# A change to a kernel

A Trainium2 kernel in raw Bass. Each change is traced through the code before it is run; then its result is given, and at the end why.

## The inputs

From the reference program:

~~~python
kernel_name = 'mk_xattn_ffn_d1_seqx_r8_1d647a'
~~~

The reference program's inputs, by name, type and shape:

~~~text
x: float32 [2, 512, 128]
ctx_1024: float32 [2, 77, 128]
L0_xattn_q_w: float32 [128, 128]
L0_xattn_q_b: float32 [128]
L0_xattn_k_w: float32 [128, 128]
L0_xattn_k_b: float32 [128]
L0_xattn_v_w: float32 [128, 128]
L0_xattn_v_b: float32 [128]
L0_xattn_o_w: float32 [128, 128]
L0_xattn_o_b: float32 [128]
L0_ffn_gate_w: float32 [8, 128]
L0_ffn_w_gate: float32 [8, 128, 176]
L0_ffn_w_up: float32 [8, 128, 176]
L0_ffn_w_down: float32 [8, 176, 128]
L0_ffn_sw_gate: float32 [128, 352]
L0_ffn_sw_up: float32 [128, 352]
L0_ffn_sw_down: float32 [352, 128]
~~~

## The kernel

This version passes the check below. Parts that the changes do not touch are left out, as marked.

~~~python
from contextlib import ExitStack
import numpy as np
import concourse.bass as bass
from concourse import mybir
F32 = mybir.dt.float32
F32R = mybir.dt.float32r
BF16 = mybir.dt.bfloat16
ALU = mybir.AluOpType
ACT = mybir.ActivationFunctionType
AX = mybir.AxisListType
P = 128
D = 128
NB = 2
S = 512
S_CTX = 77
WINDOW = 64
H = 16
DH = D // H
E = 8
F = 176
FS = 2 * F
HID = E * F + FS
NCH = -(-HID // P)
NEXP = E * F // P
NSH = NCH - NEXP
NARROW = FS - (NSH - 1) * P
assert NEXP * P == E * F
CW = 3 * P
GT = 4 * P
HALVES = [slice(0, GT // 2), slice(GT // 2, GT)]
LAST = 2 * NCH - 1
ORDER = [list(range(NCH)), [*range(NSH - 1), *range(NSH, NCH), NSH - 1]]
PIECES = [(0, 1), (1, 4), (4, E)]
RAW = 4
LN_EPS = 1e-5
TOP_SCALE = 2.5
TOP_EPS = 1e-20
MASKED = -1e30
TILES = [
# ... lines 40 to 48 left out
NT = len(TILES)
OB = 3
GROUPS = [[3, 4, 5, 6], [7, 0, 1, 2]]
ATT_ROWS = [128, 128, 64]
NPOS = 160
NQ = NB * NPOS
KEY2 = 128 - WINDOW
NK2 = S_CTX - KEY2
H2 = H // 2
R2 = H2 * NK2
STEPS = [(0, g) for g in range(4)] + [(1, g) for g in range(4)] + [(2, 0)]
def columns(**widths):
    at, found = 0, {}
    for name, w in widths.items():
        found[name] = (at, at + w)
        at += w
    return found, at
C1, C1_W = columns(ident=P, half=8, eps=1, thr=E * E)
C2, C2_W = columns(cos=NPOS, sin=NPOS, m16=H, m4=4, m8=H2, valid=1)
AW, AW_W = columns(ctxT=NB * S_CTX, kw=D, kws=D, bias=6, gw=E, vw=D, ctx2T=NB * R2, qw=D, qws=D, ow=D)
N_WARM = 10
AW_PARTS = [0, AW["vw"][0], AW["qw"][0], AW_W]
CB_W = P + S_CTX + NK2
def build(nc, x, x_turned, attw, c1, c2, cbf, wall, comb_rows, out):
    with ExitStack() as ctx:
        def sb(name, shape, dt=F32):
            return ctx.enter_context(nc.sbuf_tensor(name, shape, dt))
        def sem(name):
            return ctx.enter_context(nc.semaphore(name))
# ... lines 78 to 97 left out
        vpair = sb("vpair", [P, NB, H2, 2, DH + 1])
        v2 = sb("v2", [R2, NB, D])
        vbd2 = sb("vbd2", [R2, NB, 2, H2, DH + 1])
        smax = sb("smax", [P, 8, 4])
        smax2 = sb("smax2", [64, H])
        prob = sb("prob", [P, 8, 4, S_CTX])
        near = sb("near", [P, 8, 4, KEY2])
        far = sb("far", [P, 8, 4, NK2])
        prob2 = sb("prob2", [64, H, NK2])
        probT = sb("probT", [P, 2, 4 * P])
        rden = sb("rden", [P, 3, H])
        cn = sb("cn", [P, 3, D])
# ... lines 110 to 128 left out
        bank = [ctx.enter_context(nc.psum_tensor(f"bank{i}", [P, 512], F32)) for i in range(8)]
# ... lines 130 to 134 left out
        route_ps = (att[2], att[1])
        pT_ps = [att[2], att[0]]
        ctx_ps = [bank[4], att[1], att[2]]
        TC, PC = 256, 384
        ld_xf, ld_xa, ld_x7 = sem("ld_xf"), sem("ld_xa"), sem("ld_x7")
# ... lines 140 to 144 left out
        W_LOADS = [(0, 1), (1, 3), (3, 6), (6, 10), (10, NCH)]
# ... lines 146 to 157 left out
        scores_done, scores_read, prob_ready = sem("scores_done"), sem("scores_read"), sem("prob_ready")
        pT_done, pT_read, ctx_done = sem("pT_done"), sem("pT_read"), sem("ctx_done")
        cn_ready, cT_ps, cT_ready = sem("cn_ready"), sem("cT_ps"), sem("cT_ready")
        o_ps, x1_ready = sem("o_ps"), sem("x1_ready")
# ... lines 162 to 172 left out
        cc = {n: c1_sb[:, a:b] for n, (a, b) in C1.items()} | {n: c2_sb[:, a:b] for n, (a, b) in C2.items()}
        ident = cc["ident"]
        identb, mask01, mask2 = cb[:, 0:P], cb[:, P:P + S_CTX], cb[:, P + S_CTX:CB_W]
        nk = NB * S_CTX
        ob = xob[:, OB, :]
        def slots(a, b):
            off = int(a >= OB)
            return slice(a + off, b + off)
        def x_tile(t):
            return xob[:, t + int(t >= OB), :]
        def gate_bank(m):
            if m in (1, 3):
                return att[1]
            if m == EXP_UNIT:
                return att[1]
            return att[0] if m > NCH and (m - NCH) % 2 else gate_ps
        def chunk(m):
            return ORDER[m // NCH][m % NCH]
        def width(m):
            return NARROW if chunk(m) == NSH - 1 else P
        def is_expert(m):
            return chunk(m) >= NSH
        def scaled_before(m):
            return sum(is_expert(n) for n in range(m))
        def wait_scaled(engine, m):
            engine.wait_ge(scaled, scaled_before(m) + 1)
        def wait_hidden(engine, m):
            if is_expert(m):
                wait_scaled(engine, m)
            else:
                engine.wait_ge(prod_done, m + 1)
        def batches(t):
            return [(t, 0, P)] if t < 2 else [(0, 0, 32), (1, 32, 64)]
        block = ctx.enter_context(nc.Block())
        @block.sync
# ... lines 208 to 219 left out
            def load_spread(g):
                sp.wait_ge(combT_ready, g + 1)
                sp.dma_start(comb_rows[g], combT[:, g, :]).then_inc(comb_stored, 16)
                sp.wait_ge(comb_stored, 16 * (g + 1))
                for i, (a, b) in enumerate(PIECES):
                    if g == 1:
                        sp.wait_ge(scaled, b)
                    sp.dma_start(spread[:, a:b, :], comb_rows[g:g + 1, a:b, :].partition_broadcast(P)).then_inc(ld_spread[i], 16)
                if g == 1:
                    sp.wait_ge(scaled, NEXP)
                sp.dma_start(spread[:, E, :], comb_rows[g, :, None, :].to_broadcast([E, P // E, GT])).then_inc(ld_spread[-1], 16)
            def store(g, halves):
                for half in halves:
                    sp.wait_ge(y_ready, 2 * g + half + 1)
                    cols = slice(256 * half, 256 * half + 256)
                    sp.dma_start(out[:, g, cols], xrT[:, g, cols]).then_inc(stored, 16)
# ... lines 236 to 241 left out
        def _(pool):
            n_raw, n_var = [0], [3]
            def then(ins):
                n_raw[0] += 1
                ins.then_inc(pool_raw, 1)
                pool.wait_ge(pool_raw, n_raw[0])
            def make_rstd(a, b):
                n_var[0] += 1
                pool.wait_ge(var_ready, n_var[0])
                then(nc.gpsimd.tensor_scalar(rstd[:, a:b], mv[:, a:b, 1], LN_EPS, None, ALU.add))
                nc.gpsimd.tensor_tensor(rstd[:, a:b], rstd[:, a:b], cc["half"][:, 0:b - a], ALU.pow).then_inc(rstd_ready, 1)
            def weights_low(c):
                pool.wait_ge(w_hi_ready, c + 1)
                nc.gpsimd.tensor_tensor(w_lo[:, c, :], w[:, c, :], w_hi[:, c, :].bitcast(F32), ALU.subtract).then_inc(w_lo_ready, 1)
            def block_keys():
                pool.wait_ge(kT_ready, 1)
                keys_ = kT[:].rearrange("p (b k) -> p b k", b=NB)
                nc.gpsimd.tensor_tensor(kbd[:], keys_[:, :, None, :].to_broadcast([P, NB, 4, S_CTX]),
                                        cc["m4"][:, None, :, None].to_broadcast([P, NB, 4, S_CTX]), ALU.mult).then_inc(kbd_ready, 1)
            def block_last_keys():
                keys_ = kT[:].rearrange("p (b k) -> p b k", b=NB)[:, :, KEY2:S_CTX]
                nc.gpsimd.tensor_tensor(kbd2[:], keys_[:, :, None, :].to_broadcast([P, NB, H, NK2]),
                                        cc["m16"][:, None, :, None].to_broadcast([P, NB, H, NK2]), ALU.mult).then_inc(kbd_ready, 1)
            def block_last_values():
                pool.wait_ge(v_ready, 1)
                m8 = cc["m8"][0:R2, None, :]
                bd = vbd2[:].rearrange("r b j h d -> r (b j) h d")
                nc.gpsimd.tensor_copy(bd[:, :, :, DH], m8.to_broadcast([R2, 2 * NB, H2]))
                nc.gpsimd.tensor_tensor(bd[:, :, :, 0:DH], v2[:].rearrange("r b (j h d) -> r (b j) h d", j=2, h=H2),
                                        m8[:, :, :, None].to_broadcast([R2, 2 * NB, H2, DH]), ALU.mult).then_inc(v2_ready, 1)
            def scale_hidden(m):
                g, c = m // NCH, chunk(m)
                piece = [i for i, (a, b) in enumerate(PIECES + [(E, NEXP)]) if a <= c - NSH < b][0]
                pool.wait_ge(prod_done, m + 1)
                pool.wait_ge(ld_spread[piece], 16 * (g + 1))
                if m >= 4:
                    pool.wait_ge(hi_done, m - 3)
                    pool.wait_ge(lo_done, m - 3)
                nc.gpsimd.tensor_tensor(hid[:, m % 4, :], raw[:, m % RAW, :], spread[:, min(c - NSH, E), :],
                                        ALU.mult).then_inc(scaled, 1)
            def add_ob(a, b):
                nc.gpsimd.tensor_tensor(xob[:, slots(a, b), :], xob[:, slots(a, b), :], ob[:, None, :].to_broadcast([P, b - a, D]),
                                        ALU.add).then_inc(pool_added, 1)
# ... lines 285 to 318 left out
        def _(act):
# ... lines 320 to 324 left out
            def weights_high(c):
                if c in [a for a, _ in W_LOADS]:
                    act.wait_ge(ld_w[[a for a, _ in W_LOADS].index(c)], 16)
                nc.scalar.copy(w_hi[:, c, :], w[:, c, :]).then_inc(w_hi_ready, 1)
            def xT_high(g):
                act.wait_ge(xT_ps, g + 1)
                nc.scalar.copy(xT_hi[:, g, :], att[0][:, :]).then_inc(xT_hi_ready, 1)
            def xrT_copy():
                act.wait_ge(xrT_ps, 1)
                nc.scalar.copy(xrT[:, 1, :], att[2][:, :]).then_inc(xrT_ready, 1)
            def values():
                act.wait_ge(v_ps, 1)
                act.wait_ge(pair_blank, 1)
                nc.scalar.copy(v2[:], value_ps[0:R2, NB * D:2 * NB * D].rearrange("k (b d) -> k b d", b=NB))
                for e in range(2):
                    rows_ = slice(KEY2 * e, KEY2 * e + KEY2)
                    pairs = value_ps[rows_, 0:NB * D].rearrange("k (n e d) -> k n e d", e=2, d=DH)
                    last = nc.scalar.copy(vpair[rows_, :, :, e, 0:DH].rearrange("k b j d -> k (b j) d"), pairs[:, :, e, :])
                last.then_inc(v_ready, 1)
            def route_exp(g):
                act.wait_ge(logit_read, g + 1)
                nc.scalar.activation(lexp[:, g], lexp[:, g], ACT.Exp).then_inc(lexp_ready, 1)
            def combT_copy(g):
                act.wait_ge(combT_ps, g + 1)
                nc.scalar.copy(combT[:, g, :], turned_ps[g][0:E, :]).then_inc(combT_ready, 1)
            def attend_exp(steps):
                for s in steps:
                    act.wait_ge(scores_read, s + 1)
                    if s == 8:
                        nc.scalar.activation(prob2[:], prob2[:], ACT.Exp).then_inc(prob_ready, 1)
                        continue
                    nc.scalar.activation(near[:, s], prob[:, s, :, 0:KEY2], ACT.Exp).then_inc(prob_ready, 1)
                    if s % 2:
                        nc.scalar.activation(far[:, s - 1:s + 1], prob[:, s - 1:s + 1, :, KEY2:S_CTX], ACT.Exp).then_inc(far_ready, 1)
            def silu(m):
                wc = width(m)
                act.wait_ge(gate_done, m + 1)
                if m >= 3:
                    act.wait_ge(prod_done, m - 2)
                nc.scalar.activation(sg[0:wc, m % 3, :], gate_bank(m)[0:wc, :], ACT.Silu).then_inc(silu_done, 1)
            def hidden_high(m):
                wc = width(m)
                wait_hidden(act, m)
                if m >= 4:
                    act.wait_ge(down_done, m - 3)
                nc.scalar.copy(hid_hi[0:wc, m % 4, :], hid[0:wc, m % 4, :]).then_inc(hi_done, 1)
            def ctxT_copy(t):
                r = ATT_ROWS[t]
                act.wait_ge(cT_ps, t + 1)
                nc.scalar.activation(cT[:, t, 0:r], ctx_ps[t][:, TC:TC + r], ACT.Identity, bias=aw["bias"][:, 5:6]).then_inc(cT_ready, 1)
            def scale_rows(tiles, n):
                act.wait_ge(rstd_ready, n)
                for i, t in enumerate(tiles):
                    act.wait_ge(xn_centred, n + i)
                    nc.scalar.activation(xn[:, t, :], xn[:, t, :], ACT.Copy, scale=rstd[:, t:t + 1]).then_inc(xn_scaled, 1)
            def deviation(a, b, n):
                act.wait_ge(var_ready, n)
                nc.scalar.activation(sd[:, a:b], mv[:, a:b, 1], ACT.Sqrt, bias=cc["eps"]).then_inc(sd_ready, 1)
# ... lines 383 to 427 left out
                if m == NCH - 2:
                    scale_rows([0], 2)
                if m == 4:
                    values()
                if m == NCH:
                    xrT_copy()
            for h, cols in enumerate(HALVES):
                act.wait_ge(last_hid, h + 1)
                nc.scalar.copy(last_hid_hi[0:NARROW, cols], hid[0:NARROW, LAST % 4, cols]).then_inc(last_hi, 1)
            hidden_high(LAST - 1)
            act.wait_ge(y_ready, 4)
            act.dma_start(out[:, 1, HALVES[1]], xrT[:, 1, HALVES[1]]).then_inc(stored, 16)
        @block.vector
        def _(dve):
            n_raw, n_norm = [0], [0]
            def mark(ins):
                n_raw[0] += 1
                ins.then_inc(dve_raw, 1)
                return n_raw[0]
            def then(ins):
                dve.wait_ge(dve_raw, mark(ins))
            def norm_stats(tiles, at):
                for i, t in enumerate(tiles):
                    last = nc.vector.bn_stats(stats[:, at + i, :], x_tile(t))
                then(last)
                for i in range(len(tiles)):
                    last = nc.vector.bn_aggr(mv[:, at + i, :], stats[:, at + i, :])
                last.then_inc(var_ready, 1)
            def centre(tiles, n):
                dve.wait_ge(var_ready, n)
                for t in tiles:
                    nc.vector.tensor_scalar(xn[:, t, :], x_tile(t), mv[:, t, 0:1], None, ALU.subtract).then_inc(xn_centred, 1)
            def normalise(tiles, at):
                n_norm[0] += 1
                dve.wait_ge(sd_ready, n_norm[0])
                then(nc.vector.reciprocal(rstd[:, at:at + len(tiles)], sd[:, at:at + len(tiles)]))
                for i, t in enumerate(tiles):
                    last = nc.vector.tensor_scalar(xn[:, at + i, :], x_tile(t), mv[:, at + i, 0:1],
                                                   rstd[:, at + i:at + i + 1], ALU.subtract, ALU.mult)
                    if at < NT:
                        last.then_inc(xn_ready, 1)
                return last
            def add_ob(a, b):
                return nc.vector.tensor_tensor(xob[:, slots(a, b), :], xob[:, slots(a, b), :],
                                               ob[:, None, :].to_broadcast([P, b - a, D]), ALU.add)
            def xT_low(g):
                dve.wait_ge(xT_hi_ready, g + 1)
                nc.vector.tensor_tensor(xT_lo[:, g, :], att[0][:, :], xT_hi[:, g, :].bitcast(F32),
                                        ALU.subtract).then_inc(xT_lo_ready, 1)
            def route_parts(g):
                r = route_ps[g]
                per_token = lambda at: r[:, at:at + 4 * E].rearrange("p (t e) -> p t e", t=4)
                return {"logits": r[:, 0:8 * E].rearrange("p (t s e) -> p t e s", t=4, s=2), "lg": per_token(64),
                        "tsum": r[:, 96:100], "pairs": r[:, 128:384].rearrange("p (t e j) -> p t e j", t=4, e=E),
                        "flat": r[:, 128:384].rearrange("p (t f) -> p t f", t=4),
                        "rank": per_token(384), "sel": per_token(416)}
            def route_shift(g):
                ps = route_parts(g)
                dve.wait_ge(logit_ps, g + 1)
                then(nc.vector.tensor_reduce(ps["lg"], ps["logits"], AX.X, ALU.add))
                then(nc.vector.tensor_reduce(lmax[:, g, :], ps["lg"], AX.X, ALU.max))
                nc.vector.tensor_tensor(lexp[:, g], ps["lg"], lmax[:, g, :, None].to_broadcast([P, 4, E]),
                                        ALU.subtract).then_inc(logit_read, 1)
            def route_rank(g):
                ps = route_parts(g)
                then(nc.vector.tensor_copy(lg[:, g], ps["lg"]))
                then(nc.vector.tensor_tensor(ps["pairs"], ps["lg"][:, :, None, :].to_broadcast([P, 4, E, E]),
                                             lg[:, g, :, :, None].to_broadcast([P, 4, E, E]), ALU.subtract))
                then(nc.vector.tensor_tensor(ps["flat"], ps["flat"], cc["thr"][:, None, :].to_broadcast([P, 4, E * E]), ALU.is_ge))
                then(nc.vector.tensor_reduce(ps["rank"], ps["pairs"], AX.X, ALU.add))
            def route(g):
                ps = route_parts(g)
                dve.wait_ge(lexp_ready, g + 1)
                nc.vector.tensor_reduce(lsum[:, g, :], lexp[:, g], AX.X, ALU.add)
                then(nc.vector.scalar_tensor_tensor(out=ps["sel"], in0=ps["rank"], scalar=1.5, in1=lexp[:, g],
                                                    op0=ALU.is_lt, op1=ALU.mult))
                then(nc.vector.tensor_reduce(ps["tsum"], ps["sel"], AX.X, ALU.add))
                then(nc.vector.scalar_tensor_tensor(out=tsum[:, g, :], in0=lsum[:, g, :], scalar=TOP_EPS, in1=ps["tsum"],
                                                    op0=ALU.mult, op1=ALU.add))
                then(nc.vector.reciprocal(trec[:, g, :], tsum[:, g, :]))
                nc.vector.scalar_tensor_tensor(out=comb[:, g], in0=ps["sel"], scalar=TOP_SCALE,
                                               in1=trec[:, g, :, None].to_broadcast([P, 4, E]),
                                               op0=ALU.mult, op1=ALU.mult).then_inc(comb_ready, 1)
            def rope(dst, in1, in2, bias1, bias2, n):
                parts = lambda ap: ap.rearrange("p (b n) -> p b n", b=NB)
                cos, sin = (cc[k][:, None, 0:n].to_broadcast([P, NB, n]) for k in ("cos", "sin"))
                nc.vector.scalar_tensor_tensor(out=parts(dst), in0=parts(in1), scalar=bias1, in1=cos, op0=ALU.add, op1=ALU.mult)
                then(nc.vector.scalar_tensor_tensor(out=parts(in2), in0=parts(in2), scalar=bias2, in1=sin, op0=ALU.add, op1=ALU.mult))
                return nc.vector.tensor_tensor(dst, dst, in2, ALU.add)
            def keys():
                dve.wait_ge(k_ps, 1)
                dve.wait_ge(ld_c2, 16)
                rope(kT[:], att[1][:, 0:nk], att[1][:, nk:2 * nk], aw["bias"][:, 2:3], aw["bias"][:, 3:4], S_CTX).then_inc(kT_ready, 1)
            def queries():
                dve.wait_ge(q_ps, 1)
                rope(qT[:], down_ps[0][:, 0:NQ], att[0][:, 0:NQ], aw["bias"][:, 0:1], aw["bias"][:, 1:2], NPOS).then_inc(q_ready, 1)
            def softmax_max(s):
                dve.wait_ge(scores_done, 1 + [j for j, steps in enumerate(SCORES) if s in steps][0])
                if s < 8:
                    sc_ = scores_ps[s][:, 0:4 * S_CTX].rearrange("q (h k) -> q h k", h=4)
                    top, dst, shape = smax[:, s, :], prob[:, s], [P, 4, S_CTX]
                else:
                    sc_ = scores_ps[s][0:64, 0:H * NK2].rearrange("q (h k) -> q h k", h=H)
                    top, dst, shape = smax2[:], prob2[:], [64, H, NK2]
                then(nc.vector.tensor_reduce(top, sc_, AX.X, ALU.max))
                nc.vector.tensor_tensor(dst, sc_, top[:, :, None].to_broadcast(shape), ALU.subtract).then_inc(scores_read, 1)
            def probT_copy(p):
                dve.wait_ge(pT_done, p + 1)
                if p >= 2:
                    dve.wait_ge(ctx_done, p - 1)
                r, n = (P, 4 * P) if p % 3 < 2 else (R2, 2 * P if p == 2 else 3 * P)
                nc.vector.tensor_copy(probT[0:r, p % 2, 0:n], pT_ps[p % 2][0:r, 0:n]).then_inc(pT_read, 1)
            def ctx_norm(t):
                r = ATT_ROWS[t]
                dve.wait_ge(ctx_done, (3, 6, 7)[t])
                cv = ctx_ps[t][0:r, 0:H * (DH + 1)].rearrange("q (h d) -> q h d", h=H)
                then(nc.vector.reciprocal(rden[0:r, t, :], cv[:, :, DH]))
                nc.vector.tensor_tensor(cn[0:r, t, :].rearrange("q (h d) -> q h d", h=H), cv[:, :, 0:DH],
                                        rden[0:r, t, :, None].to_broadcast([r, H, DH]), ALU.mult).then_inc(cn_ready, 1)
            def add_attention(t):
                r = ATT_ROWS[t]
                dve.wait_ge(o_ps, t + 1)
                dve.wait_ge(pool_added, 3)
                scalar = 1.0 if t < 2 else cc["valid"][0:r, :]
                ins = nc.vector.scalar_tensor_tensor(out=x_tile(t)[0:r], in0=ctx_ps[t][0:r, PC:PC + D], scalar=scalar,
                                                     in1=x_tile(t)[0:r], op0=ALU.mult, op1=ALU.add)
                ins.then_inc(x1_ready, 1)
                dve.wait_ge(x1_ready, t + 1)
                if t == 2:
                    norm_stats([1, 2], 1)
                    centre([1, 2], 6)
            def hidden(m):
                wc = width(m)
                dve.wait_ge(silu_done, m + 1)
                dve.wait_ge(up_done, m + 1)
                if is_expert(m):
                    dst = raw[:, m % RAW, :]
                    for n in [n for n in range(m - RAW, -1, -RAW) if is_expert(n)][0:1]:
                        wait_scaled(dve, n)
                else:
                    dst = hid[0:wc, m % 4, :]
                    if m >= 4:
                        dve.wait_ge(hi_done, m - 3)
                        dve.wait_ge(lo_done, m - 3)
                nc.vector.tensor_tensor(dst, sg[0:wc, m % 3, :], up_ps[m % 2][0:wc, :], ALU.mult).then_inc(prod_done, 1)
            def hidden_low(m):
                wc = width(m)
                dve.wait_ge(hi_done, m + 1)
                if m >= 4:
                    dve.wait_ge(down_done, m - 3)
                nc.vector.tensor_tensor(hid_lo[0:wc, m % 4, :], hid[0:wc, m % 4, :],
                                        hid_hi[0:wc, m % 4, :].bitcast(F32), ALU.subtract).then_inc(lo_done, 1)
            def hidden_last():
                m, s, wc = LAST, LAST % 4, width(LAST)
                dve.wait_ge(silu_done, m + 1)
                dve.wait_ge(up_done, m + 1)
                dve.wait_ge(hi_done, m - 3)
                dve.wait_ge(lo_done, m - 3)
                for cols in HALVES:
                    nc.vector.tensor_tensor(hid[0:wc, s, cols], sg[0:wc, m % 3, cols], up_ps[m % 2][0:wc, cols], ALU.mult).then_inc(last_hid, 1)
                hidden_low(m - 2)
                for h, cols in enumerate(HALVES):
                    dve.wait_ge(last_hi, h + 1)
                    nc.vector.tensor_tensor(last_hid_lo[0:wc, cols], hid[0:wc, s, cols], last_hid_hi[0:wc, cols].bitcast(F32),
                                            ALU.subtract).then_inc(last_lo, 1)
                hidden_low(m - 1)
            def finish_first():
                dve.wait_ge(down_done, NCH)
                dve.wait_ge(ld_xT, 16)
                for cols in HALVES:
                    nc.vector.scalar_tensor_tensor(out=xrT[:, 0, cols], in0=down_ps[0][:, cols], scalar=aw["bias"][:, 4:5],
                                                   in1=xrT[:, 0, cols], op0=ALU.add, op1=ALU.add).then_inc(y_ready, 1)
            def finish_last():
                dve.wait_ge(xrT_ready, 1)
                dve.wait_ge(down_done, LAST - 1)
                nc.vector.tensor_tensor(xrT[:, 1, :], down_ps[1][:, :], xrT[:, 1, :], ALU.add).then_inc(summed, 1)
                dve.wait_ge(summed, 1)
                for h, cols in enumerate(HALVES):
                    dve.wait_ge(end_done, h + 1)
                    nc.vector.tensor_tensor(xrT[:, 1, cols], end_ps[h][:, cols], xrT[:, 1, cols], ALU.add).then_inc(y_ready, 1)
            nc.vector.memset(idle[:], 0.0).then_inc(idle_zeroed, 1)
            zeroed = mark(nc.vector.memset(vpair[:], 0.0))
            dve.wait_ge(dve_raw, zeroed)
            for e in range(2):
                last = nc.vector.memset(vpair[KEY2 * e:KEY2 * e + KEY2, :, :, e, DH], 1.0)
            last.then_inc(pair_blank, 1)
            dve.wait_ge(ld_xf, 16)
            then(add_ob(3, 5))
            norm_stats([3, 4], 3)
            dve.wait_ge(pool_added, 1)
            norm_stats([5, 6], 5)
            normalise([3, 4], 3)
            normalise([5, 6], 5)
            dve.wait_ge(ld_xa, 16)
            norm_stats([0, 1, 2], NT)
            xT_low(0)
            normalise([0, 1, 2], NT).then_inc(xn1_ready, 1)
            route_shift(0)
            keys()
            route_rank(0)
            route(0)
            for m in range(2 * NCH):
                if m == NCH:
                    route(1)
                if m == NCH + 4:
                    finish_first()
                for i in (2 * m, 2 * m + 1):
                    for n, at in SOFTMAX_AT.items():
                        if at == i:
                            softmax_max(n)
                    for step, n in ATTENTION.get(i, []):
                        if step == "turn_probs":
                            probT_copy(n)
                            if n == 5:
                                hidden_low(EXP_UNIT)
                            if n in (2, 3):
                                hidden(EXP_UNIT + n - 2)
                            if n == 2:
                                dve.wait_ge(pool_added, 2)
                                norm_stats([7], 7)
                                centre([7], 4)
                        if step == "context" and n in (2, 5, 6):
# ... lines 650 to 674 left out
        def _(pe):
            def turn_x(g):
                for i, t in enumerate(GROUPS[g]):
                    pe.wait_ge(xn_ready if g == 0 else xn_scaled, i + 1)
                    last = nc.tensor.transpose(att[0][:, i * P:(i + 1) * P], xn[:, t, :], ident)
                last.then_inc(xT_ps, 1)
            def turn_xr():
                for i, t in enumerate(GROUPS[1]):
                    last = nc.tensor.transpose(att[2][:, i * P:(i + 1) * P], x_tile(t), ident)
                last.then_inc(xrT_ps, 1)
            def logits(g):
                bl = route_ps[g]
                pe.wait_ge(xT_lo_ready, g + 1)
                for i in range(4):
                    o, c = bl[:, 2 * i * E:2 * (i + 1) * E], slice(i * P, (i + 1) * P)
                    nc.tensor.matmul(o, xT_hi[:, g, c], gw_hl[:], start=True, stop=False)
                    last = nc.tensor.matmul(o, xT_lo[:, g, c], gw_hl[:], start=False, stop=True)
                last.then_inc(logit_ps, 1)
            def turn_comb(g):
                pe.wait_ge(comb_ready, g + 1)
                for i in range(4):
                    last = nc.tensor.transpose(turned_ps[g][0:E, i * P:(i + 1) * P], comb[:, g, i, :], ident)
                last.then_inc(combT_ps, 1)
            def product(dst, c, cols, g, done, begun=False):
                wh, wl = w_hi[:, c, cols], w_lo[:, c, cols]
                if not begun:
                    nc.tensor.matmul(dst, wh, xT_hi[:, g, :], start=True, stop=False)
                nc.tensor.matmul(dst, wh, xT_lo[:, g, :], start=False, stop=False)
                nc.tensor.matmul(dst, wl, xT_hi[:, g, :], start=False, stop=True).then_inc(done, 1)
            def gate(m):
                g, c = m // NCH, chunk(m)
                wc = width(m)
                if g == 0:
                    pe.wait_ge(w_lo_ready, c + 1)
                if m == NCH:
                    pe.wait_ge(xT_lo_ready, 2)
                if m == EXP_UNIT:
                    pe.wait_ge(scores_read, 6)
                elif m == 1:
                    pe.wait_ge(kT_ready, 1)
                elif 1 <= m <= NCH:
                    pe.wait_ge(silu_done, m - 1 if m in (2, 3, 4, EXP_UNIT + 1) else m)
                elif m > NCH + 1:
                    pe.wait_ge(silu_done, m - 1)
                product(gate_bank(m)[0:wc, :], c, slice(0, wc), g, gate_done, m == NCH)
            def up(m):
                g, c = m // NCH, chunk(m)
                wc = width(m)
                if m >= 2:
                    pe.wait_ge(prod_done, m - 1)
                product(up_ps[m % 2][0:wc, :], c, slice(P, P + wc), g, up_done, m == NCH)
            def down(m):
                down_high(m)
                down_low(m)
            def down_high(m):
                c, j = chunk(m), m % NCH
                wc = width(m)
                wh, wl = w_hi[0:wc, c, 2 * P:3 * P], w_lo[0:wc, c, 2 * P:3 * P]
                if m == 0:
                    pe.wait_ge(scores_read, 1)
                pe.wait_ge(hi_done, m + 1)
                for wx in (wh, wl):
                    nc.tensor.matmul(down_ps[m // NCH][:, :], wx, hid_hi[0:wc, m % 4, :], start=(j == 0 and wx is wh), stop=False)
            def down_low(m):
                c, j = chunk(m), m % NCH
                wc = width(m)
                pe.wait_ge(lo_done, m + 1)
                nc.tensor.matmul(down_ps[m // NCH][:, :], w_hi[0:wc, c, 2 * P:3 * P], hid_lo[0:wc, m % 4, :],
                                 start=False, stop=(m in (NCH - 1, LAST - 2))).then_inc(down_done, 1)
            def down_end():
                pe.wait_ge(y_ready, 2)
                pe.wait_ge(xrT_ready, 1)
                for m in (LAST, LAST - 1):
                    c, wc = chunk(m), width(m)
                    hi = last_hid_hi[0:wc] if m == LAST else hid_hi[0:wc, m % 4]
                    for h, cols in enumerate(HALVES):
                        pe.wait_ge(*((last_hi, h + 1) if m == LAST else (hi_done, m + 1)))
                        for wx in (w_hi, w_lo):
                            nc.tensor.matmul(end_ps[h][:, cols], wx[0:wc, c, 2 * P:3 * P], hi[:, cols],
                                             start=(m == LAST and wx is w_hi), stop=False, skip_group_check=True)
                for h, cols in enumerate(HALVES):
                    for m in (LAST, LAST - 1):
                        c, wc = chunk(m), width(m)
                        lo = last_hid_lo[0:wc] if m == LAST else hid_lo[0:wc, m % 4]
                        pe.wait_ge(*((last_lo, h + 1) if m == LAST else (lo_done, m + 1)))
                        last = nc.tensor.matmul(end_ps[h][:, cols], w_hi[0:wc, c, 2 * P:3 * P], lo[:, cols],
                                                start=False, stop=(m == LAST - 1), skip_group_check=True)
                    last.then_inc(end_done, 1)
            def scores(j):
                steps = SCORES[j]
                if j == 0:
                    pe.wait_ge(ld_cb, 16)
                    pe.wait_ge(kbd_ready, 1)
                    pe.wait_ge(q_ready, 1)
                    pe.wait_ge(combT_ready, 1)
                    pe.wait_ge(silu_done, 4)
                if 7 in steps:
                    pe.wait_ge(v_ready, 1)
                if j == 1:
                    pe.wait_ge(scores_read, 4)
                if j == 2:
                    pe.wait_ge(scores_read, 5)
                if j == len(SCORES) - 1:
                    pe.wait_ge(kbd_ready, 2)
                    dst, t = scores_ps[steps[0]], 2
                    nc.tensor.matmul(dst[0:64, 0:H * NK2], identb[0:64, 0:64], mask2[0:64, None, :].to_broadcast([64, H, NK2]),
                                     start=True, stop=False, skip_group_check=True)
                    for b, q0, q1_ in batches(t):
                        last = nc.tensor.matmul(dst[q0:q1_, 0:H * NK2], qT[:, b * NPOS + P:(b + 1) * NPOS],
                                                kbd2[:, b], start=False, stop=True, skip_group_check=True)
                    last.then_inc(scores_done, 1)
                    return
                for s in steps:
                    nc.tensor.matmul(scores_ps[s][:, 0:4 * S_CTX], identb, mask01[:, None, :].to_broadcast([P, 4, S_CTX]),
                                     start=True, stop=False, skip_group_check=True)
                for s in steps:
                    t, g = STEPS[s]
                    heads = slice(32 * g, 32 * g + 32)
                    last = nc.tensor.matmul(scores_ps[s][:, 0:4 * S_CTX], qT[heads, t * NPOS:t * NPOS + P],
                                            kbd[heads, t].rearrange("p h k -> p (h k)"),
                                            start=False, stop=True, skip_group_check=True)
                last.then_inc(scores_done, 1)
            def turn_probs(p):
                pe.wait_ge(prob_ready, (2, 4, 4, 6, 8, 9)[p])
                if p in (2, 5):
                    pe.wait_ge(far_ready, 2 if p == 2 else 4)
                if p == 0:
                    pe.wait_ge(scores_read, 9)
                    pe.wait_ge(combT_ready, 1)
                if p >= 2:
                    pe.wait_ge(pT_read, p - 1)
                t, part = divmod(p, 3)
                if part < 2:
                    for j in range(4):
                        turned = near[:, 4 * t + 2 * part + j // 2, 2 * (j % 2):2 * (j % 2) + 2, :].rearrange("q h k -> q (h k)")
                        last = nc.tensor.transpose(pT_ps[p % 2][:, j * P:(j + 1) * P], turned, ident)
                else:
                    for j in range(2):
                        turned = far[:, 4 * t + 2 * j:4 * t + 2 * j + 2, :, :].rearrange("q s h k -> q (s h k)")
                        last = nc.tensor.transpose(pT_ps[p % 2][0:R2, j * P:(j + 1) * P], turned, ident)
                    for j in range(2 if t == 1 else 0):
                        turned = prob2[:, j * H2:(j + 1) * H2, :].rearrange("q h k -> q (h k)")
                        last = nc.tensor.transpose(pT_ps[p % 2][0:R2, 2 * P + j * 64:2 * P + (j + 1) * 64], turned, ident[0:64, 0:64])
                last.then_inc(pT_done, 1)
            def context(p):
                t, part = divmod(p, 3)
                w_ = H2 * (DH + 1)
                pe.wait_ge(pT_read, min(p + 1, 6))
                if p == 3:
                    pe.wait_ge(silu_done, EXP_UNIT + 1)
                if p == 2:
                    pe.wait_ge(v2_ready, 1)
                if p == 6:
                    for b, q0, q1_ in batches(t):
                        for j in range(2):
                            last = nc.tensor.matmul(ctx_ps[t][q0:q1_, j * w_:(j + 1) * w_],
                                                    probT[0:R2, 1, 2 * P + j * 64 + q0:2 * P + j * 64 + q1_],
                                                    vbd2[:, b, j].rearrange("r h d -> r (h d)"), start=True, stop=True)
                elif part < 2:
                    for j in range(4):
                        n = 4 * part + j
                        last = nc.tensor.matmul(ctx_ps[t][:, 2 * n * (DH + 1):2 * (n + 1) * (DH + 1)],
                                                probT[:, p % 2, j * P:(j + 1) * P], vpair[:, t, n].rearrange("r e d -> r (e d)"),
                                                start=(n == 0), stop=False, skip_group_check=True)
                else:
                    for j in range(2):
                        last = nc.tensor.matmul(ctx_ps[t][:, j * w_:(j + 1) * w_], probT[0:R2, p % 2, j * P:(j + 1) * P],
                                                vbd2[:, t, j].rearrange("r h d -> r (h d)"), start=False, stop=True, skip_group_check=True)
                last.then_inc(ctx_done, 1)
            def turn_ctx(t):
                r = ATT_ROWS[t]
                pe.wait_ge(cn_ready, t + 1)
                nc.tensor.transpose(ctx_ps[t][:, TC:TC + r], cn[0:r, t, :], ident[0:r, 0:r]).then_inc(cT_ps, 1)
            def project_out(t):
                r = ATT_ROWS[t]
                pe.wait_ge(cT_ready, t + 1)
                nc.tensor.matmul(ctx_ps[t][0:r, PC:PC + D], cT[:, t, 0:r], aw["ow"], start=True, stop=True).then_inc(o_ps, 1)
            def project_near():
                pe.wait_ge(ld_values, 16)
                for b in range(NB):
                    near_ctx = aw["ctxT"][:, b * S_CTX:b * S_CTX + KEY2]
                    for e in range(2):
                        nc.tensor.matmul(value_ps[KEY2 * e:KEY2 * e + KEY2, b * D:(b + 1) * D], near_ctx, aw["vw"], start=True, stop=True)
            def project_far():
                for b in range(NB):
                    last = nc.tensor.matmul(value_ps[0:R2, (NB + b) * D:(NB + b + 1) * D], aw["ctx2T"][:, b * R2:(b + 1) * R2],
                                            aw["vw"], start=True, stop=True)
                last.then_inc(v_ps, 1)
            def keep_warm(n):
                for _ in range(n):
                    nc.tensor.matmul(att[2][:, :], idle[:, 0:P], idle[:], start=True, stop=True)
            pe.wait_ge(idle_zeroed, 1)
            keep_warm(N_WARM)
            pe.wait_ge(ld_keys, 16)
            nc.tensor.matmul(att[1][:, 0:nk], aw["kw"], aw["ctxT"], start=True, stop=True)
            nc.tensor.matmul(att[1][:, nk:2 * nk], aw["kws"], aw["ctxT"], start=True, stop=True).then_inc(k_ps, 1)
            project_near()
            pe.wait_ge(ld_c1, 16)
            turn_x(0)
            project_far()
            pe.wait_ge(w_hi_ready, 1)
            pe.wait_ge(xT_hi_ready, 1)
            nc.tensor.matmul(gate_ps[:, :], w_hi[:, 0, 0:P], xT_hi[:, 0, :], start=True, stop=False)
            nc.tensor.matmul(up_ps[0][:, :], w_hi[:, 0, P:2 * P], xT_hi[:, 0, :], start=True, stop=False)
            pe.wait_ge(pool_gw, 1)
            logits(0)
            pe.wait_ge(xn1_ready, 1)
            for t in range(3):
                r = ATT_ROWS[t]
                by_batch = down_ps[0][:, 0:NQ].rearrange("p (b n) -> p b n", b=NB)
                dst = by_batch[:, t, 0:P] if t < 2 else by_batch[:, :, P:NPOS]
                last = nc.tensor.transpose(dst, xn[0:r, NT + t, :], ident[0:r, 0:r])
            last.then_inc(xn1T_ps, 1)
            pe.wait_ge(w_lo_ready, 1)
            nc.tensor.matmul(gate_ps[:, :], w_hi[:, 0, 0:P], xT_lo[:, 0, :], start=False, stop=False)
            nc.tensor.matmul(gate_ps[:, :], w_lo[:, 0, 0:P], xT_hi[:, 0, :], start=False, stop=True).then_inc(gate_done, 1)
            nc.tensor.matmul(up_ps[0][:, :], w_hi[:, 0, P:2 * P], xT_lo[:, 0, :], start=False, stop=False)
            nc.tensor.matmul(up_ps[0][:, :], w_lo[:, 0, P:2 * P], xT_hi[:, 0, :], start=False, stop=True).then_inc(up_done, 1)
            pe.wait_ge(ld_queries, 16)
            pe.wait_ge(xn1T_ready, 1)
            nc.tensor.matmul(down_ps[0][:, 0:NQ], aw["qw"], xn1T[:], start=True, stop=True)
            nc.tensor.matmul(att[0][:, 0:NQ], aw["qws"], xn1T[:], start=True, stop=True).then_inc(q_ps, 1)
            for m in range(2 * NCH):
                g, c = divmod(m, NCH)
                for i in (2 * m, 2 * m + 1):
                    if i in COMB_AT:
                        turn_comb(g)
                    if m and i % 2:
                        up(m)
                    elif m:
                        gate(m)
                    for step, n in ATTENTION.get(i, []):
                        {"scores": scores, "turn_probs": turn_probs, "context": context,
                         "turn_ctx": turn_ctx, "project": project_out, "down": down}[step](n)
                for n in DOWN_AT.get(m, [m - 4]):
                    if n >= 0:
                        down(n)
                if m == NCH - 1:
                    down(NCH - 5)
                    turn_x(1)
                    turn_xr()
                    down(NCH - 4)
                    pe.wait_ge(silu_done, NCH)
                    pe.wait_ge(xT_hi_ready, 2)
                    nc.tensor.matmul(gate_bank(NCH)[:, :], w_hi[:, 0, 0:P], xT_hi[:, 1, :], start=True, stop=False)
                    pe.wait_ge(prod_done, NCH - 1)
                    nc.tensor.matmul(up_ps[0][:, :], w_hi[:, 0, P:2 * P], xT_hi[:, 1, :], start=True, stop=False)
                    logits(1)
            down_end()
HIGH_SPLIT_AT = {1: [4], 3: [5], 4: [6], 5: [7], 6: [8, 9, 10], 9: [11], 10: [12, 13]}
LOW_SPLIT_AT = {1: [4], 3: [5, 6], 4: [7], 6: [8], 7: [9], 8: [10], 9: [11], 10: [12], 11: [13]}
TURN = NCH + 4
LOW_AT = {TURN: [], TURN + 1: [TURN - 2], TURN + 2: [TURN - 1], TURN + 3: [TURN], TURN + 4: [TURN + 1, TURN + 2]}
EXP_UNIT = 8
HIGH_AT = LOW_AT | {EXP_UNIT - 1: [EXP_UNIT - 2], EXP_UNIT: []}
LOW_AT = LOW_AT | {EXP_UNIT + 1: [], EXP_UNIT + 2: [EXP_UNIT - 1], NCH - 1: []}
HIDDEN_AT = {EXP_UNIT: [], EXP_UNIT + 1: []}
DOWN_AT = {4: [], EXP_UNIT + 1: [], NCH - 3: [], NCH - 1: [], NCH: [], LAST - 1: [], LAST: [LAST - 5, LAST - 4, LAST - 3, LAST - 2]}
COMB_AT = [5, 2 * NCH + 4]
SCORES = [[0, 1, 2, 3], [4, 5, 6, 7], [8]]
SCORES_AT = [8, 12, 15]
SOFTMAX_AT = {0: 8, 1: 8, 2: 8, 3: 8, 4: 12, 5: 12, 6: 12, 8: 16}
ATTENTION = {i: [("scores", j)] for j, i in enumerate(SCORES_AT)} | {
    19: [("turn_probs", 0), ("turn_probs", 1), ("down", EXP_UNIT - 3), ("context", 0), ("turn_probs", 2), ("context", 1),
         ("turn_probs", 3), ("context", 2)],
    21: [("turn_probs", 4), ("context", 3), ("turn_ctx", 0)],
    22: [("turn_probs", 5), ("context", 4), ("project", 0)],
    23: [("context", 5), ("context", 6), ("down", NCH - 7), ("turn_ctx", 1), ("turn_ctx", 2)],
    24: [("project", 1), ("project", 2)],
    10: [("down", 0)],
}
def steps_at(step, n):
    return [i for i, steps in ATTENTION.items() if (step, n) in steps][0]
def positions(tile):
    return np.concatenate([np.arange(p, p + n) for _, p, n in TILES[tile]])
def rope_tables(pos, scale):
    half = DH // 2
    freqs = np.float32(1.0) / np.float32(10000.0) ** (np.arange(half, dtype=np.float32) / np.float32(half))
    ang = pos.astype(np.float32)[None, :] * freqs[:, None]
    cos, sin = np.cos(ang), np.sin(ang)
    cos = np.tile(np.concatenate([cos, cos]), (H, 1)) * scale
    sin = np.tile(np.concatenate([-sin, sin]), (H, 1)) * scale
    return cos.astype(np.float32), sin.astype(np.float32)
def constants():
    c1 = np.zeros((P, C1_W), np.float32)
    c2 = np.zeros((P, C2_W), np.float32)
    def put(name, value):
        dst, where = (c1, C1) if name in C1 else (c2, C2)
        a, b = where[name]
        dst[:, a:b] = value
    put("ident", np.eye(P))
    put("half", -0.5)
    put("eps", LN_EPS)
# ... lines 968 to 980 left out
    def mask(pos, keys):
        return np.where((keys[None, :] <= pos[:, None]) & (keys[None, :] >= pos[:, None] - WINDOW), 0.0, MASKED)
    cbf = np.zeros((P, CB_W), np.float32)
    cbf[:, 0:P] = np.eye(P)
    cbf[:, P:P + S_CTX] = mask(positions(0), np.arange(S_CTX))
    cbf[:, P + S_CTX:] = mask(positions(2), np.arange(KEY2, S_CTX))
    return c1, c2, cbf
def kernel(**inputs):
# ... lines 989 to 994 left out
    swap = np.arange(D).reshape(H, 2, DH // 2)[:, ::-1].reshape(D)
    ctx2 = np.repeat(a["ctx_1024"][:, None, KEY2:, :], H2, axis=1)
    att = {
        "ctxT": a["ctx_1024"].reshape(NB * S_CTX, D).T,
        "ctx2T": ctx2.reshape(NB * R2, D).T,
        "kw": a["L0_xattn_k_w"].T, "kws": a["L0_xattn_k_w"][swap].T, "vw": a["L0_xattn_v_w"].T,
        "qw": a["L0_xattn_q_w"].T, "qws": a["L0_xattn_q_w"][swap].T, "ow": a["L0_xattn_o_w"].T,
# ... lines 1002 to 1005 left out
    def features(experts, shared):
        rest = experts[:, :, P:].reshape(E, D, NEXP - E, P // E).transpose(1, 2, 0, 3).reshape(D, (NEXP - E) * P)
        full = experts[:, :, 0:P].transpose(1, 0, 2).reshape(D, E * P)
        flat = np.concatenate([shared, np.zeros((D, NCH * P - HID), np.float32), full, rest], axis=1)
        return flat.reshape(D, NCH, P)
# ... lines 1011 to 1022 left out
    args = [nc.dram_tensor(n, v.shape, mybir.dt.from_np(v.dtype), kind="ExternalInput").ap() for n, v in arrays.items()]
    args.append(nc.dram_tensor("comb_rows", (2, E, GT), F32, kind="Internal").ap())
    args.append(nc.dram_tensor("outT", (D, 2, 4 * P), F32, kind="ExternalOutput").ap())
# ... lines 1026 to 1029 left out
    for g, tiles in enumerate(GROUPS):
# ... lines 1031 to 1037 left out
~~~

## The check

Each version is built for the chip and then run in the instruction-level simulator with its race detector on. The run must end, and the outputs must be finite and agree with the reference within bounds. A version can fail by a data race, a semaphore race, a deadlock, NaN or inf, wrong values, a read of memory that it has not written, or a refusal by the build. The simulator fills memory that was never written with NaN and refuses most reads of bytes that still belong to an earlier tile.

## Change 1, to the kernel above

~~~diff
--- before.py
+++ after.py
@@ -535,7 +535,7 @@
                 dve.wait_ge(pT_done, p + 1)
                 if p >= 2:
                     dve.wait_ge(ctx_done, p - 1)
-                r, n = (P, 4 * P) if p % 3 < 2 else (R2, 2 * P if p == 2 else 3 * P)
+                r, n = (P, 4 * P) if p % 3 < 2 else (R2, P if p == 2 else 2 * P)
                 nc.vector.tensor_copy(probT[0:r, p % 2, 0:n], pT_ps[p % 2][0:r, 0:n]).then_inc(pT_read, 1)
             def ctx_norm(t):
                 r = ATT_ROWS[t]
@@ -810,11 +810,11 @@
                         last = nc.tensor.transpose(pT_ps[p % 2][:, j * P:(j + 1) * P], turned, ident)
                 else:
                     for j in range(2):
-                        turned = far[:, 4 * t + 2 * j:4 * t + 2 * j + 2, :, :].rearrange("q s h k -> q (s h k)")
-                        last = nc.tensor.transpose(pT_ps[p % 2][0:R2, j * P:(j + 1) * P], turned, ident)
+                        turned = far[KEY2:P, 4 * t + 2 * j:4 * t + 2 * j + 2, :, :].rearrange("q s h k -> q (s h k)")
+                        last = nc.tensor.transpose(pT_ps[p % 2][0:R2, j * 64:(j + 1) * 64], turned, ident[KEY2:P, KEY2:P])
                     for j in range(2 if t == 1 else 0):
                         turned = prob2[:, j * H2:(j + 1) * H2, :].rearrange("q h k -> q (h k)")
-                        last = nc.tensor.transpose(pT_ps[p % 2][0:R2, 2 * P + j * 64:2 * P + (j + 1) * 64], turned, ident[0:64, 0:64])
+                        last = nc.tensor.transpose(pT_ps[p % 2][0:R2, P + j * 64:P + (j + 1) * 64], turned, ident[0:64, 0:64])
                 last.then_inc(pT_done, 1)
             def context(p):
                 t, part = divmod(p, 3)
@@ -828,7 +828,7 @@
                     for b, q0, q1_ in batches(t):
                         for j in range(2):
                             last = nc.tensor.matmul(ctx_ps[t][q0:q1_, j * w_:(j + 1) * w_],
-                                                    probT[0:R2, 1, 2 * P + j * 64 + q0:2 * P + j * 64 + q1_],
+                                                    probT[0:R2, 1, P + j * 64 + q0:P + j * 64 + q1_],
                                                     vbd2[:, b, j].rearrange("r h d -> r (h d)"), start=True, stop=True)
                 elif part < 2:
                     for j in range(4):
@@ -838,7 +838,7 @@
                                                 start=(n == 0), stop=False, skip_group_check=True)
                 else:
                     for j in range(2):
-                        last = nc.tensor.matmul(ctx_ps[t][:, j * w_:(j + 1) * w_], probT[0:R2, p % 2, j * P:(j + 1) * P],
+                        last = nc.tensor.matmul(ctx_ps[t][KEY2:P, j * w_:(j + 1) * w_], probT[0:R2, p % 2, j * 64:(j + 1) * 64],
                                                 vbd2[:, t, j].rearrange("r h d -> r (h d)"), start=False, stop=True, skip_group_check=True)
                 last.then_inc(ctx_done, 1)
             def turn_ctx(t):
~~~

### Trace

1. The hunks in order.
- `probT_copy`: for parts 2 and 5 the copied width falls from 256/384 to 128/256 columns of `probT` slots 0 and 1, read from `pT_ps` (att[2], att[0]).
- `turn_probs`: the far transposes read partitions 64:128 of `far` against `ident[64:128, 64:128]` and write 64 columns each. The `prob2` transposes move to columns 128 and 192.
- `context(6)`: its `probT` offset moves from 256 to 128.
- `context(2)` and `context(5)`: the far product writes only partitions 64:128 of `ctx_ps[t]`, with 64 stationary columns.
- No semaphore line changes.

2. Constants: KEY2 = 128 - 64 = 64, NK2 = 77 - 64 = 13, H2 = 8, R2 = 104, and `w_` = 8*9 = 72.

3. Are values lost for queries 0..63? The mask allows `keys <= pos`, and the far keys are 64..76. If tiles 0 and 1 hold positions 0..127, as `qT[heads, t * NPOS:t * NPOS + P]` suggests, queries 0..63 see no far key. Their terms are exp(-1e30 - max) = 0, so dropping them leaves both numerator and denominator alone. The body of TILES is left out, but this indexing supports the reading.

4. Do the columns agree?
- At p=2 the far transposes with j=0,1 fill columns 0:64 and 64:128 of att[2], the copy takes 0:128 into slot 0, and `context(2)` reads `j * 64:(j + 1) * 64`.
- At p=5 far fills 0:128 and `prob2` fills 128:192 and 192:256 of att[0]. The copy takes 256 into slot 1, and `context(6)` reads at most 128 + 64 + 64 = 256.
- Every column read has been written, on rows 0:104. The stale or unwritten read is ruled out.

5. Are the operands legal? The far input is [64, 2*4*13 = 104] starting at partition 64, and the identity is [64, 64] also starting at 64. The output is [104, 64] starting at 0. In `context`, K is 104 on both sides and the output starts at 64 with 64 rows. `project_near` already writes rows 64:128 from a full contraction. Start partitions are multiples of 32 and widths fit one bank.

6. Does the accumulation still land? `context(0)` has start=True only at n=0. Its n=0..3 and `context(1)`'s n=4..7 cover columns 0:144 on all 128 partitions. `context(2)` then adds with start=False on partitions 64:128, columns 0:72 and 72:144. The bits are set there, so it adds. Rows 0:63 keep the near sum and never receive stop=True. The Trainium skill's PSUM page gives the last flag no effect, and these calls carry `skip_group_check=True`. The values hold.

7. Do the waits still count? `pT_done`, `pT_read` and `ctx_done` each rise once per part as before. `context(5)` and `context(6)` wait for six copies, and slot reuse at p=2 waits for `pT_read` 1 and the copy for `ctx_done` 1. No cycle is introduced.

8. Do the transposes in part 5 now occupy different array rows? Before, far used K=128, covering every row group, and `prob2` used rows 0:64, so they shared rows. Now far j=0,1 uses rows 64:128 and `prob2` j=0,1 uses rows 0:64: disjoint row tiles of equal size. Far j=1 and `prob2` j=0 are adjacent on the queue with nothing between, and both write att[0], partitions 0:104, at columns 64:128 and 128:192. The columns are disjoint, but the bank and quadrants are the same.

9. Does queue order close this? The Trainium skill's PSUM page says that different row tiles may not access one bank at the same time, that software must synchronise them, and that such pairs raise a collision at four or more fp32 columns. Here each has 64. The TensorE page says matmuls on different row groups run concurrently, while starting and finishing in order; that order does not keep their writes apart. No wait lies between the two loops, so the conflict stays open.

10. Elsewhere? In `scores` the 32-row tiles within a group write separate `scores_ps[s]` entries. At p=2 both transposes use the same row tile. The column tile in `context(2)` shares rows with its neighbours. Only p=5 mixes disjoint row tiles in one bank with no wait between them.

11. Values, bounds, counts and accumulation hold. The fault standing is the unordered pair of row-tile writes into att[0] at p=5. The forecast is a PSUM bank conflict, with doubt over whether the race detector distinguishes row tiles on one queue.

Verdict before the run: it fails with a data race (chance of passing: 46 in 100).

### Result

The version failed with a data race.

~~~text
PsumBankConflict: PSUM bank conflict (core 0): PE WRITE(bank5) and the earlier PE WRITE(bank5) both use PSUM bank 5, partitions 0-31, and nothing orders them: the earlier instruction is PE instruction #183 and engine PE is only synchronized with PE instructions through #163. PSUM collision: two Tensor Engine matmuls from different row tiles (stationary operands at SBUF partitions 64 and 0, tiling mode 64x128) write the same PSUM bank quadrant (partitions 0-103 and 0-103) without ordering. The PE array runs different row tiles of one tiling mode concurrently; on trn2 this is NRT error 1004 (PSUM_COLLISION) at 4 or more fp32 columns per matmul and silently wrong sums at 1-2 columns.
Prior Instruction I-1203 :  PE Matmult out=[dt.float32@bank5_set+64:[[512, 104], [1, 64]]] in=[dt.float32@c1_sb_set+12928:[[201, 64], [1, 64]], dt.float32@far_set+26936:[[416, 64], [1, 104]]] start_tensor_calc=True stop_tensor_calc=True is_transpose=True tile_size=(64, 128) tile_position=(64, 0) 
Current Instruction I-1204 :  PE Matmult out=[dt.float32@bank5_set+128:[[512, 104], [1, 64]]] in=[dt.float32@c1_sb_set:[[201, 64], [1, 64]], dt.float32@prob2_set:[[208, 64], [1, 104]]] start_tensor_calc=True stop_tensor_calc=True is_transpose=True tile_size=(64, 128) tile_position=(0, 0) 
~~~

## Trying a fix

Steps 8 and 9 found it: I-1203 is the far transpose with j=1 (partition 64, bank5+64) and I-1204 the `prob2` transpose with j=0 (partition 0, bank5+128), at p=5. A completion wait between those loops must order the two row tiles.

~~~diff
--- before.py
+++ after.py
@@ -158,4 +158,5 @@
         scores_done, scores_read, prob_ready = sem("scores_done"), sem("scores_read"), sem("prob_ready")
         pT_done, pT_read, ctx_done = sem("pT_done"), sem("pT_read"), sem("ctx_done")
+        far_turned = sem("far_turned")
         cn_ready, cT_ps, cT_ready = sem("cn_ready"), sem("cT_ps"), sem("cT_ready")
         o_ps, x1_ready = sem("o_ps"), sem("x1_ready")
@@ -813,4 +814,7 @@
                         turned = far[KEY2:P, 4 * t + 2 * j:4 * t + 2 * j + 2, :, :].rearrange("q s h k -> q (s h k)")
                         last = nc.tensor.transpose(pT_ps[p % 2][0:R2, j * 64:(j + 1) * 64], turned, ident[KEY2:P, KEY2:P])
+                    if t == 1:
+                        last.then_inc(far_turned, 1)
+                        pe.wait_ge(far_turned, 1)
                     for j in range(2 if t == 1 else 0):
                         turned = prob2[:, j * H2:(j + 1) * H2, :].rearrange("q h k -> q (h k)")
~~~

The second far transpose raises `far_turned` on completion, and the TensorE queue waits for it before the first `prob2` transpose, so both far writes have ended. The branch runs once, at p=5, so a count of 1 suffices; `pT_done` still rises once, on the last `prob2` transpose. The far transposes are already issued, so no cycle arises. One more semaphore and a later hidden fault in the narrowed context product are the remaining risks, both small. Chance of passing: 90 in 100.

The patched version passed the check.

The run confirms the cure: the wait on `far_turned` orders the far transposes before the `prob2` ones, though the patched version was not run on a chip. It keeps all of the change and gives up only the overlap of those two pairs at part 5. The cause's "must order the two row tiles" is too strong: a separate bank, or full-height far transposes in part 5, would also remove the conflict. No other printed place shows the slip.

## Why change 1 failed

The rule that decides the case is in the Trainium skill's PSUM page: TensorE writes from different row tiles may not reach one bank at the same time, and software must order them. Disjoint columns do not help.

Before the change the far transposes contracted all 128 partitions, so they shared array rows with the `prob2` transposes.

A chip would be exposed to the same fault: the page measured the collision error at widths well below these.

The trace in hindsight. The forecast was right. Steps 8 and 9 decided it and hold: step 8 named the adjacent pair, and step 9 applied the row-tile rule. Step 3 rests partly on the left-out body of TILES, and step 10 takes the `scores_ps` entries to be separate banks, though their definition is left out. The result settles the doubt in step 11: the detector does tell row tiles on one queue apart.

To carry over. When a matmul or transpose is trimmed to fewer contraction partitions, check its TensorE neighbours that only queue order separates: a tile on other array rows writing the same PSUM bank and quadrant can collide even at disjoint columns.
